# A change to a kernel

A Trainium2 kernel in raw Bass. Each change is traced through the code before it is run; then its result is given, and at the end why.

## The inputs

From the reference program:

~~~python
kernel_name = 'mk_metaformer_d2_conv_nchw128_r2_895375'
~~~

The reference program's inputs, by name, type and shape:

~~~text
x: float32 [8, 64, 112, 112]
L0_conv_wq: float32 [32, 64]
L0_conv_wk: float32 [32, 64]
L0_conv_wv: float32 [32, 64]
L0_conv_wo: float32 [64, 32]
L0_conv_bn_gamma: float32 [64]
L0_conv_bn_beta: float32 [64]
L0_conv_bn_mean: float32 [64]
L0_conv_bn_var: float32 [64]
L0_ffn_router_w: float32 [64, 8]
L0_ffn_router_b: float32 [8]
L0_ffn_expert_w: float32 [8, 64, 64]
L0_ffn_expert_b: float32 [8, 64]
L1_conv_pos: float32 [1, 64, 8, 8]
L1_conv_W_in: float32 [64, 256]
L1_conv_conv_w: float32 [128, 4]
L1_conv_conv_b: float32 [128]
L1_conv_W_xproj: float32 [128, 36]
L1_conv_W_dt: float32 [4, 128]
L1_conv_b_dt: float32 [128]
L1_conv_A_log: float32 [128, 16]
L1_conv_Dp: float32 [128]
L1_conv_W_out: float32 [128, 64]
L1_ffn_gate_w: float32 [32, 64]
L1_ffn_gate_b: float32 [32]
L1_ffn_weight1: float32 [32, 65, 256]
L1_ffn_weight2: float32 [32, 257, 64]
~~~

## The kernel

This version passes the check below. Parts that the changes do not touch are left out, as marked.

~~~python
from contextlib import ExitStack
import concourse.bass as bass
from concourse import mybir
F32 = mybir.dt.float32
BF16 = mybir.dt.bfloat16
U32 = mybir.dt.uint32
ALU = mybir.AluOpType
ACT = mybir.ActivationFunctionType
AX = mybir.AxisListType
P = 128
C = 64
WIN = 7
WT = WIN * WIN
WP = 64
NE = 8
WS = 8
ST = WS * WS
CONV = 4
NS = 16
RK = 4
DI = 128
EC = 32
HID = 256
TOPK = 8
BANK = 512
SLOTS = 2
RESET = 1.0e15
BIG = 1.0e30
UNIT = 16
TILES = 2 * UNIT
RA = 4
RH = 8
RC = 8
SMALL = 17
TAKEN = -3.0e38
def banks(n):
    return [(a, min(a + BANK, n)) for a in range(0, n, BANK)]
def program(nc, x, wq, wk, wv, wo, gamma, beta, mean, var, router_w, router_b, expert_w, expert_b,
            pos, w_in, conv_w, conv_b, w_xproj, w_dt, b_dt, a_log, d_skip, w_out,
            gate_w, gate_b, weight1, weight2, out, x2, x3, logits, tokens):
    B, _, H, W = x.shape
    HW = H * W
    NP = B // 2
    TA = WIN * W
    NWA = W // WIN
    SA = H // WIN
    TB = WS * W
    NWB = W // WS
    SB = H // WS
    NCH = TB // P
    def pairs(t):
        return t.rearrange("(k i) c h w -> k (i c) (h w)", i=2)
    x_v, out_v = pairs(x), pairs(out)
    with ExitStack() as top:
        def sbuf(name, shape, dt=F32, on=top):
            return on.enter_context(nc.sbuf_tensor(name, shape, dt))
        def psum(name, shape, dt=F32, on=top):
            return on.enter_context(nc.psum_tensor(name, shape, dt))
        phase_sems = []
        def new_sem(name, turn=0):
            handle = nc.alloc_semaphore(name=name)
            phase_sems.append(handle)
            if turn:
                nc.sync.sem_inc(handle, turn)
            return handle
        def end_phase():
            nc.clear_and_free_semaphores(phase_sems)
            phase_sems.clear()
            nc.all_engine_barrier()
        def new_sems(name, n=SLOTS, turn=0):
            return [new_sem(f"{name}{i}", turn) for i in range(n)]
        ident = sbuf("ident", [P, P])
        center = sbuf("center", [P, P])
# ... lines 74 to 101 left out
        w_exp = sbuf("w_exp", [P, NE // 2, C], on=own)
        b_exp = sbuf("b_exp", [2 * NE, P], on=own)
        with ExitStack() as st:
# ... lines 105 to 120 left out
            acts = new_sem("setup_acts")
            prods = new_sem("setup_prods")
            dves = new_sem("setup_dves")
            loads = []
            for i in range(2):
                c0 = C * i
                loads += [
                    (wq2[:, i, :], wq), (wv2[:, i, :], wv),
                    (w_router[c0:c0 + C, NE * i:NE * i + NE], router_w),
                    (w_exp[c0:c0 + C, :, :], expert_w.rearrange("(p e) d c -> e d p c", e=2)[i]),
                    (pos_t[c0:c0 + C, :], pos.rearrange("a c h w -> (a c) (h w)")),
                    (w_in_t[c0:c0 + C, :], w_in),
                    (w_gate[c0:c0 + C, EC * i:EC * i + EC], gate_w.rearrange("e c -> c e")),
                    (b_gate[EC * i:EC * i + EC, :], gate_b.rearrange("(e a) -> e a", a=1)),
                ]
                loads.append((b_exp[NE * i:NE * i + NE, c0:c0 + C], expert_b))
            for n, v in enumerate((gamma, beta, mean, var)):
                loads.append((bn_row[:, n, :], v.partition_broadcast(P)))
            for b in range(4):
                for m in range(4):
                    loads.append((decay[:, b, m:m + 1], a_log.rearrange("(b j) (m n) -> b m j n", j=32, n=4)[b, m]))
            loads += [
                (wk_t[:, :], wk), (wo_t[:, :], wo.rearrange("o m -> m o")),
                (b_router[:, :], router_b.partition_broadcast(P)),
                (taps[:, :, :].rearrange("p d k -> p (d k)"), conv_w.rearrange("d k -> (d k)").partition_broadcast(P)),
                (conv_bias[:, :], conv_b.rearrange("(c a) -> c a", a=1)),
                (wx2[:, 0:2 * NS], w_xproj[:, RK:]), (wx2[:, 2 * NS:], w_xproj[:, RK:]), (wx4[:, :], w_xproj[:, 0:RK].rearrange("d r -> r d")),
                (wdt[:, :], w_dt), (dt_bias[:, :], b_dt.rearrange("(c a) -> c a", a=1)),
                (skip_col[:, :], d_skip.rearrange("(c a) -> c a", a=1)),
                (w_out_t[:, :], w_out),
            ]
            with nc.Block() as block:
                @block.sync
                def _(sp):
                    sp.wait_ge(zeroed, 7)
                    for dst, src in loads:
                        with nc.allow_non_contiguous_dma(reason="small weights, once"):
                            sp.dma_start(dst, src).then_inc(loaded, 16)
                    sp.wait_ge(loaded, 16 * len(loads))
                @block.gpsimd
                def _(pool):
                    g = nc.gpsimd
                    n = [0]
                    def link(ins):
                        n[0] += 1
                        ins.then_inc(masks, 1)
                        pool.wait_ge(masks, n[0])
                    def mark(t, pattern, base=0):
                        link(g.affine_select(out=t, in_=t, compare_op=ALU.not_equal, fill=1.0, base=base,
                                             pattern=pattern, channel_multiplier=1))
# ... lines 171 to 181 left out
                def _(act):
                    act.wait_ge(zeroed, 10)
                    act.wait_ge(loaded, 16 * len(loads))
                    nc.scalar.activation(inv_row[:], bn_row[:, 3, :], ACT.Ln, bias=eps_bn[:]).then_inc(acts, 1)
                    act.wait_ge(acts, 1)
                    nc.scalar.activation(inv_row[:], inv_row[:], ACT.Exp, scale=-0.5).then_inc(acts, 1)
                    nc.scalar.activation(decay[:], decay[:], ACT.Exp).then_inc(acts, 1)
                @block.tensor
                def _(pe):
                    pe.wait_ge(loaded, 16 * len(loads))
                    nc.tensor.matmul(pq[:, 0:C], wq2[:].rearrange("m i c -> m (i c)"), wk_t[:],
                                     start=True, stop=True).then_inc(prods, 1)
                    nc.tensor.matmul(pv[:, 0:C], wv2[:].rearrange("m i c -> m (i c)"), wo_t[:],
                                     start=True, stop=True).then_inc(prods, 1)
                    nc.tensor.matmul(pd[:, 0:DI], wx4[:], wdt[:], start=True, stop=True).then_inc(prods, 1)
                @block.vector
                def _(dve):
# ... lines 199 to 209 left out
                    def link(ins):
                        n[0] += 1
                        ins.then_inc(dves, 1)
                        dve.wait_ge(dves, n[0])
# ... lines 214 to 232 left out
        def phase_a():
            HALF = SA // SLOTS
            with ExitStack() as st:
                def sb(name, shape, dt=F32):
                    return [sbuf(f"{name}{i}", shape, dt, st) for i in range(SLOTS)]
# ... lines 238 to 246 left out
                x1 = sb("a_x1", [P, TA])
# ... lines 248 to 258 left out
                gates_d = nc.dram_tensor("d_gates", [SLOTS, 2 * NE, TA], F32, kind="Internal").ap()
                pa = [psum(f"a_pa{i}", [P, 2 * BANK], F32, st) for i in range(SLOTS)]
                pb = [psum(f"a_pb{i}", [P, 2 * BANK], F32, st) for i in range(SLOTS)]
                def sems(name, turn=1):
                    return new_sems("a_" + name, SLOTS, turn)
                pads_zero = new_sem("a_pads")
                x_loaded, stored = sems("loaded", 16), sems("stored", 16)
                xc_ready, sq_ready, var_ready, ln_ready, rstd_ready = (sems(n) for n in ("xc", "sq", "var", "ln", "rstd"))
                xw_ready = sems("xw", 2)
                t_ready, ts_ready, score_ready, max_ready, sub_ready, exp_ready, sum_ready, rec_ready, prob_ready = (
                    sems(n) for n in ("t", "ts", "score", "max", "sub", "exp", "sum", "rec", "prob"))
                tr_ready, pt_ready, v_ready, vw_ready, o_ready, x1_ready = (
                    sems(n) for n in ("tr", "pt", "v", "vw", "o", "x1"))
                xc2_ready, sq2_ready, var2_ready, ln2_ready, rstd2_ready, xn_ready = (
                    sems(n) for n in ("xc2_", "sq2_", "var2_", "ln2_", "rstd2_", "xn"))
                rout_ready, expl_ready, gtr_ready, gt_ready = (sems(n) for n in ("rout", "expl", "gtr", "gt"))
                small = sems("small", SMALL)
                xg_ready, copied, gates_stored = sems("xg", NE), sems("copied", 32), sems("gst", 16)
                gate_in = new_sems("a_gatein", NE, 16)
                acc_ready, res_ready = sems("acc"), sems("res")
                nc.all_engine_barrier()
                def win(t):
                    return t[:].rearrange("p (r w c) -> p r w c", r=WIN, c=WIN)
                def by_win(t):
                    return t[:, :, 0:WT].rearrange("p w (r c) -> p r w c", r=WIN)
                T = NP * HALF
                def halves(eng, half):
                    half(0, 1, None, None)
                    with eng.Fori(1, T) as it:
                        half(1, it, 0, it)
                        half(0, it + 1, 1, it)
                    half(1, T, 0, T)
                    half(None, None, 1, T)
                with nc.Block() as block:
                    @block.sync
                    def _(sp):
                        def load(s, k, j, it):
                            sp.wait_ge(x1_ready[s], it)
                            sp.dma_start(xt[s][:], x_v[k, :, bass.ds((j * SLOTS + s) * TA, TA)]).then_inc(x_loaded[s], 16)
                        def store(s, it):
                            sp.wait_ge(res_ready[s], it + 1)
                            sp.dma_start(x2[:, bass.ds(((it - 1) * SLOTS + s) * TA, TA)], res[s][:]).then_inc(stored[s], 16)
                        def copies(s, it):
                            sp.wait_ge(xn_ready[s], it + 1)
                            for i in range(2):
                                src = xn[s][C * i:C * i + C, :]
                                for e in range(2):
                                    sp.dma_start(xd[2 * s + i][C * e:C * e + C, :], src).then_inc(copied[s], 16)
                        def gates(m, im):
                            own_no, other_no = 16 * im + 16, im + m
                            if not isinstance(im, int):
                                own_no, other_no = sp.snap(own_no), sp.snap(other_no)
                            sp.wait_ge(gt_ready[m], im + 1)
                            sp.dma_start(gates_d[m], gt[m][:]).then_inc(gates_stored[m], 16)
                            sp.wait_ge(acc_ready[1 - m], other_no)
                            sp.wait_ge(gates_stored[m], own_no)
                            for x in range(NE):
                                r0 = NE * (x % 2) + 2 * (x // 2)
                                src = gates_d[m, r0:r0 + 2, :].unsqueeze(1).broadcast_to([2, C, TA])
                                sp.dma_start(xg[x][:], src).then_inc(gate_in[x], 16)
                        load(0, 0, 0, 1)
                        load(1, 0, 0, 1)
                        load(0, 0, 1, 2)
                        copies(0, 1)
                        gates(0, 1)
                        load(1, 0, 1, 2)
                        copies(1, 1)
                        store(0, 1)
# ... lines 327 to 346 left out
                            sp.wait_ge(stored[s], 16 * (T + 1))
                    @block.gpsimd
                    def _(pool):
                        for s in range(SLOTS):
                            nc.gpsimd.memset(xw[s][:], 0.0).then_inc(pads_zero, 1)
                            nc.gpsimd.memset(pr[s][:], 0.0).then_inc(pads_zero, 1)
                        def half(s, it, m, im):
                            if m is None:
                                return
                            pool.wait_ge(copied[m], 64 * im + 32)
                            for x in range(NE):
                                pool.wait_ge(gate_in[x], 32 * im + 16 * m)
                                nc.gpsimd.tensor_tensor(xg[x][:], xd[2 * m + x % 2][:], xg[x][:], ALU.mult).then_inc(xg_ready[m], 1)
                        halves(pool, half)
                    @block.scalar
                    def _(act):
                        a = nc.scalar.activation
                        def half(s, it, m, im):
                            if m is not None:
                                act.wait_ge(small[m], SMALL * im + 3)
                                a(ex[m][:], lg[m][:], ACT.Exp).then_inc(expl_ready[m], 1)
                            if s is not None:
                                act.wait_ge(xc_ready[s], it + 1)
                                a(sq[s][:], pa[s][:, 0:TA], ACT.Square).then_inc(sq_ready[s], 1)
                                act.wait_ge(var_ready[s], it + 1)
                                a(sq[s][:], pb[s][:, 0:TA], ACT.Ln, bias=eps_6[:]).then_inc(ln_ready[s], 1)
                                act.wait_ge(ln_ready[s], it + 1)
                                a(sq[s][:], sq[s][:], ACT.Exp, scale=-0.5).then_inc(rstd_ready[s], 1)
                            if m is not None:
                                act.wait_ge(gtr_ready[m], im + 1)
                                a(gt[m][:].rearrange("g (r w) -> g r w", r=WIN),
                                  pb[m][0:2 * NE, 0:WIN * P].rearrange("g (r w) -> g r w", r=WIN)[:, :, 0:W], ACT.Copy).then_inc(gt_ready[m], 1)
                            if s is not None:
                                act.wait_ge(t_ready[s], it + 1)
                                a(ts[s][:].rearrange("p w t -> p (w t)"), pb[s][:, 0:NWA * WP], ACT.Copy).then_inc(ts_ready[s], 1)
                                act.wait_ge(sub_ready[s], it + 1)
                                a(pr[s][:, :, 0:WT], pr[s][:, :, 0:WT], ACT.Exp).then_inc(exp_ready[s], 1)
                                act.wait_ge(tr_ready[s], it + 1)
                                a(pt[s][:].rearrange("p w t -> p (w t)"), pb[s][:, 0:NWA * WP], ACT.Copy).then_inc(pt_ready[s], 1)
                                act.wait_ge(xc2_ready[s], it + 1)
                                a(sq[s][:], pa[s][:, 0:TA], ACT.Square).then_inc(sq2_ready[s], 1)
                                act.wait_ge(var2_ready[s], it + 1)
                                a(sq[s][:], pb[s][:, 0:TA], ACT.Ln, bias=eps_bn[:]).then_inc(ln2_ready[s], 1)
                                act.wait_ge(ln2_ready[s], it + 1)
                                a(sq[s][:], sq[s][:], ACT.Exp, scale=-0.5).then_inc(rstd2_ready[s], 1)
# ... lines 392 to 395 left out
                    def _(dve):
# ... lines 397 to 399 left out
                        bias = b_router[0:W, :].unsqueeze(1).broadcast_to(shape)
                        def half(s, it, m, im):
                            if s is not None:
                                score = pa[s][:].rearrange("p (w t) -> p w t", t=WP)[:, :, 0:WT]
# ... lines 404 to 406 left out
                            def chain(n):
                                dve.wait_ge(small[m], SMALL * im + n)
                            if m is not None:
                                dve.wait_ge(rout_ready[m], im + 1)
                                v.tensor_tensor(lg[m][:], pa[m][0:W, 0:2 * WIN * NE].rearrange("p (r e) -> p r e", e=NE), bias,
                                                ALU.add).then_inc(small[m], 1)
# ... lines 413 to 421 left out
                                v.tensor_tensor(o1[m][:], cd[m][:], wide, ALU.is_equal).then_inc(small[m], 1)
                                dve.wait_ge(expl_ready[m], im + 1)
                                chain(6)
                                v.scalar_tensor_tensor(lg[m][:], o1[m][:], -BIG, lg[m][:], ALU.mult, ALU.add).then_inc(small[m], 1)
# ... lines 426 to 451 left out
                            if s is not None:
# ... lines 453 to 463 left out
                                v.tensor_tensor(vw[s][:], pa[s][:, 0:NWA * WP].rearrange("p (w t) -> p w t", t=P),
                                                shift[:].unsqueeze(1).broadcast_to([P, NWA // 2, P]), ALU.add).then_inc(vw_ready[s], 1)
                                dve.wait_ge(o_ready[s], it + 1)
                                v.tensor_tensor(win(x1[s]), by_win(pb[s][:].rearrange("p (w t) -> p w t", t=WP)), win(xt[s]),
                                                ALU.add).then_inc(x1_ready[s], 1)
                                dve.wait_ge(rstd2_ready[s], it + 1)
                                v.tensor_tensor(xn[s][:], pa[s][:, 0:TA], sq[s][:], ALU.mult).then_inc(xn_ready[s], 1)
                            if m is not None:
                                dve.wait_ge(acc_ready[m], im + 1)
                                dve.wait_ge(stored[m], 16 * im)
                                v.tensor_tensor(res[m][:], pa[m][:, 0:TA], x1[m][:], ALU.add).then_inc(res_ready[m], 1)
                        dve.wait_ge(pads_zero, 2 * SLOTS)
                        halves(dve, half)
                    @block.tensor
                    def _(pe):
                        mm = nc.tensor.matmul
                        def strip(dst, weight, src):
                            for a, b in banks(TA):
                                last = mm(dst[:, a:b], weight, src[:, a:b], start=True, stop=True)
                            return last
                        def half(s, it, m, im):
                            def experts(pair):
                                pe.wait_ge(xg_ready[m], NE * im + 2 * pair + 2)
                                for a, b in banks(TA):
                                    for i in range(2):
                                        mm(pa[m][C * i:C * i + C, a:b], w_exp[:, pair, :], xg[2 * pair + i][:, a:b],
                                           start=(pair == 0), stop=False)
                            if s is not None:
                                pe.wait_ge(x_loaded[s], 16 * it + 16)
                                pe.wait_ge(res_ready[s], it)
                                strip(pa[s], center[:], xt[s]).then_inc(xc_ready[s], 1)
                                pe.wait_ge(sq_ready[s], it + 1)
                                strip(pb[s], average[:], sq[s]).then_inc(var_ready[s], 1)
                            if m is not None:
                                pe.wait_ge(small[m], SMALL * im + SMALL)
                                for r in range(WIN):
                                    last = mm(pb[m][0:2 * NE, r * P:r * P + W], o1[m][:, 2 * r:2 * r + 2, :].rearrange("p i e -> p (i e)"),
                                              ident[0:W, 0:W], start=True, stop=True)
                                last.then_inc(gtr_ready[m], 1)
                            if s is not None:
                                pe.wait_ge(xw_ready[s], 2 * it + 2)
                                for a, b in banks(NWA * WP):
                                    last = mm(pb[s][:, a:b], w_qk[:], xw[s][:].rearrange("p w t -> p (w t)")[:, a:b],
                                              start=True, stop=True)
                                last.then_inc(t_ready[s], 1)
                                pe.wait_ge(pads_zero, 2 * SLOTS)
                                pe.wait_ge(ts_ready[s], it + 1)
                                for w in range(NWA):
                                    for i in range(2):
                                        r = slice(C * i, C * i + C)
                                        last = mm(pa[s][r, w * WP:w * WP + WT], ts[s][r, w, :], xw[s][r, w, 0:WT],
                                                  start=True, stop=True)
                                last.then_inc(score_ready[s], 1)
                            if m is not None:
                                experts(0)
# ... lines 519 to 538 left out
                                    for i in range(2):
                                        last = mm(pb[s][C * i:C * i + C, w * WP:w * WP + WT], vw[s][h, q, C * i:C * i + C],
                                                  pt[s][h, q, WP * i:WP * i + WT], start=True, stop=True)
                                last.then_inc(o_ready[s], 1)
                            if m is not None:
                                experts(2)
                            if s is not None:
                                pe.wait_ge(x1_ready[s], it + 1)
                                strip(pa[s], center[:], x1[s]).then_inc(xc2_ready[s], 1)
                                pe.wait_ge(sq2_ready[s], it + 1)
                                strip(pb[s], average[:], sq[s]).then_inc(var2_ready[s], 1)
                            if m is not None:
                                pe.wait_ge(gt_ready[m], im + 1)
                                experts(3)
                                for a, b in banks(TA):
                                    last = mm(pa[m][:, a:b], b_exp[:], gt[m][:, a:b], start=False, stop=True)
                                last.then_inc(acc_ready[m], 1)
                            if s is not None:
                                pe.wait_ge(xn_ready[s], it + 1)
                                for r in range(WIN):
                                    last = mm(pa[s][0:W, r * 2 * NE:(r + 1) * 2 * NE], xn[s][:, r * W:(r + 1) * W], w_router[:],
                                              start=True, stop=True)
                                last.then_inc(rout_ready[s], 1)
                        pe.wait_ge(pads_zero, 2 * SLOTS)
                        halves(pe, half)
        def phase_b():
            N = NP * SB
            HH = UNIT
            START = ("xc", "var", "conv", "z", "pre", "xp")
            EVEN = ("xc", "var", "conv", "pre", "xp", "z", "out")
            ODD = ("xc2", "var2", "conv", "pre", "xp", "z", "lgp", "tok")
            FINAL = ("out", "xc2", "var2", "lgp", "tok")
            NEXT = ("conv", "pre", "xp", "z")
            FIRST_TURN = [(0, n) for n in EVEN if n != "out"] + [(1, n) for n in NEXT]
            TURN = [(0, n) for n in EVEN] + [(1, n) for n in ODD]
            LAST_TURN = [(0, n) for n in NEXT + ("out",)] + [(1, n) for n in ("xc2", "var2", "lgp", "tok")]
            MIDDLE, FIRST, ALMOST, LAST = "middle", "first", "almost", "last"
            HALF = TB // 2
            SL = NWB * (CONV - 1 + ST)
            assert N >= 4
            def spot(i, name, it, kind):
                if kind == FIRST:
                    return len(START) + FIRST_TURN.index((i, name))
                if kind == LAST:
                    return len(START) + len(FIRST_TURN) + len(TURN) * (N - 2) + LAST_TURN.index((i, name))
                return len(TURN) * it + (len(START) + len(FIRST_TURN) - 2 * len(TURN) + TURN.index((i, name)))
            def spot_final(name):
                return len(START) + len(FIRST_TURN) + len(TURN) * (N - 2) + len(LAST_TURN) + FINAL.index(name)
            rows_d = nc.dram_tensor("d_rows", [2, 2 * NS, TB], F32, kind="Internal").ap()
            dt_d = nc.dram_tensor("d_dt", [2, P, TB], F32, kind="Internal").ap()
            dtu_d = nc.dram_tensor("d_dtu", [2, P, TB], F32, kind="Internal").ap()
            with ExitStack() as st:
                def sb(name, shape, dt=F32):
                    return sbuf("b_" + name, shape, dt, st)
                def ring(name, n):
                    return [sb(f"{name}{i}", [P, TB]) for i in range(n)]
                def sem(name, turn=1):
                    return new_sem("b_" + name, turn)
                def sems(name, n=2, turn=1):
                    return [sem(f"{name}{i}", turn) for i in range(n)]
                xt = sb("x", [P, TB])
# ... lines 600 to 635 left out
                pb_done, bt_spread, folded = (sem(n, 8) for n in ("pb", "spread", "fold"))
                sq2_ready, rstd2_ready, xl_ready = (sem(n) for n in ("sq2", "rstd2", "xl"))
                nc.all_engine_barrier()
                def win(t):
                    return t[:, 0:TB].rearrange("p (r w c) -> p r w c", r=WS, c=WS)
                def seqs(t):
                    return t[:, 0:TB].rearrange("p (w r c) -> p r w c", r=WS, c=WS)
                def half(t, k):
                    return t[:, HALF * k:HALF * k + HALF]
                def bank(t, k):
                    return t[:, BANK * k:BANK * k + HALF]
                def steps(t):
                    return t.rearrange("p (w t) -> p w t", t=ST)[:, :, 1:ST]
                tokens_v = tokens.rearrange("(i r p) c -> i p r c", i=2, p=P)
                def unit_no(i, it):
                    return it * 2 + i
                def tile_no(i, t, it):
                    return it * TILES + (UNIT * i + t + 1)
                def row_no(i, row, it):
                    return it * 8 + (4 * i + row + 1)
                def half_no(i, t, k, it):
                    return it * (2 * TILES) + (2 * UNIT * i + 2 * t + k + 1)
                def b_no(i, t, it):
                    return it * (TILES - 8) + ((UNIT - 4) * i + t - t // 4)
                def turns(unit):
                    def run(eng):
                        for i in range(2):
                            unit(i, 1, FIRST)
                        with eng.Fori(2, N - 1) as it:
                            for i in range(2):
                                unit(i, it, MIDDLE)
                        for it, kind in ((N - 1, ALMOST), (N, LAST)):
                            for i in range(2):
                                unit(i, it, kind)
                    return run
                with nc.Block() as block:
                    @block.sync
                    def _(sp):
                        def load_dts(b, par):
                            src = dt_d[par, 32 * b:32 * b + 32, :].unsqueeze(1).broadcast_to([32, 4, TB])
                            sp.dma_start(dts[b][:], src).then_inc(dts_in[b], 16)
                        def load_dus(b, par):
                            src = dtu_d[par, 32 * b:32 * b + 32, :].unsqueeze(1).broadcast_to([32, 4, TB])
                            sp.dma_start(dus[b][:], src).then_inc(dus_in[b], 16)
                        def load_bt(m, par):
                            src = rows_d[par, 4 * m:4 * m + 4, :].unsqueeze(0).broadcast_to([32, 4, TB])
                            sp.dma_start(bt[m % 2][:], src).then_inc(bt_in[m % 2], 16)
                        def load_ct(m, par):
                            src = rows_d[par, NS + 4 * m:NS + 4 * m + 4, :].unsqueeze(0).broadcast_to([32, 4, TB])
                            sp.dma_start(ct[m % 2][:], src).then_inc(ct_in[m % 2], 16)
                        def shift_seq(o):
                            sp.wait_ge(seq_ready, 2 * o + 1)
                            for i in range(2):
                                flat = seq[i][:].rearrange("p w t -> p (w t)")
                                sp.dma_start(flat[C * (1 - i):C * (1 - i) + C, 0:SL - 2],
                                             flat[C * i:C * i + C, 2:SL]).then_inc(shifted, 16)
                        def store_rows(par):
                            sp.dma_start(rows_d[par, :, :], rows[par][0:2 * NS, :]).then_inc(rows_stored[par], 16)
                        def store_dt(par, o):
                            sp.wait_ge(dt_ready, o)
                            sp.dma_start(dt_d[par, :, :], dtb[:]).then_inc(dt_stored[par], 16)
                        def store_dtu(par, o):
                            sp.wait_ge(dtu_ready, o)
                            sp.dma_start(dtu_d[par, :, :], soft[:]).then_inc(dtu_stored[par], 16)
                        def store_tokens(p):
                            for i in range(2):
                                sp.dma_start(tokens_v[i, :, bass.ds(p * NCH, NCH), :],
                                             tok[:].rearrange("p (n i c) -> p n i c", i=2, c=C)[:, :, i, :]).then_inc(tok_stored, 16)
                        def unit(i, it, kind):
# ... lines 705 to 709 left out
                            if i == 1 and kind in (FIRST, MIDDLE):
                                sp.dma_start(xt[:], x2[:, bass.ds((it + 1) * TB, TB)]).then_inc(x_loaded, 16)
                            if i == 0 and kind != FIRST:
                                sp.dma_start(xr[:], x2[:, bass.ds((it - 2) * TB, TB)]).then_inc(xr_loaded, 16)
# ... lines 714 to 751 left out
                            if i == 1 and kind != FIRST:
# ... lines 753 to 755 left out
                                store_tokens(it - 2)
                        sp.dma_start(xt[:], x2[:, 0:TB]).then_inc(x_loaded, 16)
                        sp.wait_ge(made, START.index("xc") + 2)
                        sp.dma_start(xt[:], x2[:, TB:2 * TB]).then_inc(x_loaded, 16)
                        shift_seq(1)
                        store_dt(0, 2)
# ... lines 762 to 784 left out
                    @block.gpsimd
                    def _(pool):
                        def products(j, o):
                            pool.wait_ge(l_ready, o)
                            nc.gpsimd.tensor_tensor(dtb[:], dtb[:], soft[:], ALU.add).then_inc(dt_ready, 1)
                            pool.wait_ge(dt_ready, o)
                            nc.gpsimd.tensor_tensor(soft[:], dtb[:], u[j][:], ALU.mult).then_inc(dtu_ready, 1)
                        def norm(c, o):
                            pool.wait_ge(rstd_ready, o + 1)
                            pool.wait_ge(moved, c + 2)
                            nc.gpsimd.tensor_tensor(xc[:], xc[:], sq[:], ALU.mult).then_inc(xn_ready, 1)
                        def final_norm(c, q):
                            pool.wait_ge(rstd2_ready, q + 1)
                            pool.wait_ge(moved, c + 2)
                            nc.gpsimd.tensor_tensor(xl[:], xl[:], sq2[:], ALU.mult).then_inc(xl_ready, 1)
                        def sequences(c, o, last):
                            pool.wait_ge(xn_ready, o + 1)
                            if c is not None:
                                pool.wait_ge(made, c + 2)
                                pool.wait_ge(hc_done, last)
                            for i in range(2):
                                q = slice(C * i, C * i + C)
                                if i:
                                    pool.wait_ge(seq_ready, 2 * o)
                                nc.gpsimd.tensor_tensor(seq[i][q, :, CONV - 1:].rearrange("p w (r c) -> p r w c", c=WS), win(xc)[q],
                                                        pos_t[q].rearrange("p (r c) -> p r c", c=WS).unsqueeze(2).broadcast_to([C, WS, NWB, WS]),
                                                        ALU.add).then_inc(seq_ready, 1)
                            pool.wait_ge(seq_ready, 2 * o + 1)
                        def inputs(i, m, it):
                            if m == 0:
                                pool.wait_ge(dus_in[0], 16 * unit_no(i, it))
                            pool.wait_ge(bt_in[m % 2], it * 64 + (32 * i + 16 * (m // 2)))
                            pool.wait_ge(folded, row_no(i, m, it) - 4)
                            nc.gpsimd.tensor_tensor(hh[4 * m][:], dus[0][:], bt[m % 2][:], ALU.mult).then_inc(pb_done, 1)
                        def unit(i, it, kind):
                            more = not (kind == LAST and i == 1)
                            for t in range(UNIT):
# ... lines 822 to 825 left out
                                if t % 4 == 0:
                                    pool.wait_ge(ct_in[t // 4 % 2], it * 64 + (32 * i + 16 * (t // 8)))
                                pool.wait_ge(h_done, half_no(i, t, 1, it))
                                nc.gpsimd.tensor_tensor(hh[t][:], hh[t][:], ct[t // 4 % 2][:], ALU.mult).then_inc(hc_done, 1)
# ... lines 830 to 850 left out
                        def move(c, dst, func=ACT.Copy, rows=P, **more):
                            act.wait_ge(made, c + 2)
                            a(dst, ww[0:rows, 0:TB], func, **more).then_inc(moved, 1)
                        def softplus_start(c):
                            act.wait_ge(made, c + 2)
                            a(soft[:], ww[:, 0:TB], ACT.Abs, bias=dt_bias[:]).then_inc(abs_ready, 1)
                            a(dtb[:], ww[:, 0:TB], ACT.Relu, bias=dt_bias[:]).then_inc(moved, 1)
                        def softplus_end(o):
                            act.wait_ge(abs_ready, o)
                            a(soft[:], soft[:], ACT.Exp, scale=-1.0).then_inc(e_ready, 1)
                            act.wait_ge(e_ready, o)
                            a(soft[:], soft[:], ACT.Ln, bias=one_col[:]).then_inc(l_ready, 1)
                        def norm_start(c, o):
                            act.wait_ge(seq_ready, 2 * o - 1)
                            act.wait_ge(made, c + 2)
                            a(sq[:], ww[:, 0:TB], ACT.Square).then_inc(sq_ready, 1)
                            a(xc[:], ww[:, 0:TB], ACT.Copy).then_inc(moved, 1)
                        def norm_end(c):
                            act.wait_ge(made, c + 2)
                            a(sq[:], ww[:, 0:TB], ACT.Ln, bias=eps_6[:]).then_inc(moved, 1)
                            act.wait_ge(moved, c + 2)
                            a(sq[:], sq[:], ACT.Exp, scale=-0.5).then_inc(rstd_ready, 1)
                        def final_start(c, o):
                            act.wait_ge(xl_ready, o)
                            act.wait_ge(made, c + 2)
                            a(sq2[:], ww[:, 0:TB], ACT.Square).then_inc(sq2_ready, 1)
                            a(xl[:], ww[:, 0:TB], ACT.Copy).then_inc(moved, 1)
                        def final_end(c):
                            act.wait_ge(made, c + 2)
                            a(sq2[:], ww[:, 0:TB], ACT.Ln, bias=eps_bn[:]).then_inc(moved, 1)
                            act.wait_ge(moved, c + 2)
                            a(sq2[:], sq2[:], ACT.Exp, scale=-0.5).then_inc(rstd2_ready, 1)
                        def silus(i, it, kind, o):
                            if kind == LAST and i == 1:
                                act.wait_ge(moved, spot(0, "z", it, kind) + 2)
                            else:
                                c = spot(i, "conv", it, kind)
                                act.wait_ge(skip_ready, o - 1)
                                move(c, u[1 - i][:], ACT.Silu, bias=conv_bias[:])
                                act.wait_ge(moved, c + 1)
                            a(gate[i][:], gate[i][:], ACT.Silu).then_inc(gate_ready, 1)
                            nc.scalar.preload_act_table_set("natural_log_exp_and_others")
# ... lines 893 to 953 left out
                        def inputs(t, i, it):
                            if t < 4:
                                dve.wait_ge(dus_in[t], 16 * unit_no(i, it))
                            if t % 4 == 1:
                                dve.wait_ge(bt_spread, row_no(i, t // 4, it))
                                dve.wait_ge(folded, row_no(i, t // 4, it) - 4)
                            v.tensor_tensor(hh[t][:], dus[t % 4][:], bb[:, 0:TB], ALU.mult).then_inc(b_done, 1)
                        def scan(t, i, it):
                            if t % 4:
                                dve.wait_ge(b_done, b_no(i, t, it))
                            else:
                                dve.wait_ge(pb_done, row_no(i, t // 4, it))
                            for k in range(2):
                                dve.wait_ge(a_done, half_no(i, t, k, it))
                                v.tensor_tensor_scan(half(hh[t], k), bank(aa, k), half(hh[t], k), 0.0,
                                                     ALU.mult, ALU.add).then_inc(h_done, 1)
                        def scan_before(t, i, it):
                            if t:
                                scan(t - 1, i, it)
                            elif i:
                                scan(UNIT - 1, 0, it)
                            else:
                                scan(UNIT - 1, 1, it - 1)
                        def gated(j, row, o):
                            dve.wait_ge(folded, row)
                            dve.wait_ge(gate_ready, o)
                            v.tensor_tensor(yz[j][:], yy[:, 0:TB], gate[j][:], ALU.mult).then_inc(yz_ready, 1)
                        def residual(c, q):
                            dve.wait_ge(made, c + 2)
                            dve.wait_ge(x3_stored, 16 * q)
                            dve.wait_ge(xr_loaded, 16 * q)
                            v.tensor_tensor(win(x3s), seqs(ww), win(xr), ALU.add).then_inc(moved, 1)
                        def unit(i, it, kind):
                            for t in range(UNIT):
                                if t % 4:
                                    inputs(t, i, it)
                                if not (kind == FIRST and i == 0 and t == 0):
                                    scan_before(t, i, it)
                                if t == 5 and not (kind == FIRST and i == 0):
                                    gated(1 - i, row_no(i, 0, it) - 1, unit_no(i, it) - 1)
                                if t == 14 and i == 0 and kind != FIRST:
                                    residual(spot(0, "out", it, kind), it - 1)
# ... lines 996 to 1003 left out
                        def strip(c, weight, src, rows=slice(0, P)):
                            pe.wait_ge(moved, c + 1)
                            for lo, hi in banks(TB):
                                last = mm(ww[rows, lo:hi], weight, src[:, lo:hi], start=True, stop=True)
                            last.then_inc(made, 1)
                        def windows(c, src, weights, shifts):
                            pe.wait_ge(moved, c + 1)
                            for lo, hi in banks(TB):
                                for n, (weight, shift) in enumerate(zip(weights, shifts)):
                                    last = mm(ww[:, lo:hi], weight, src[:, lo // ST:hi // ST, shift:shift + ST],
                                              start=(n == 0), stop=(n == len(weights) - 1))
                            last.then_inc(made, 1)
                        def conv(c, i, o):
                            pe.wait_ge(shifted, 32 * o)
                            windows(c, seq[i], [w_conv[:, i, k, :] for k in range(CONV // 2)], range(CONV // 2))
                        def gate_in(c, i):
                            windows(c, seq[i], [w_z[:, i, :]], [CONV - 1])
                        def norm_start(c, o):
                            pe.wait_ge(x_loaded, 16 * o)
                            strip(c, center[:], xt)
                        def norm_end(c, o):
                            pe.wait_ge(sq_ready, o + 1)
                            strip(c, average[:], sq)
                        def skip_start(i, o):
                            pe.wait_ge(yz_ready, o - 1)
                            for lo, hi in banks(TB):
                                last = mm(yy[:, lo:hi], skip[:], u[i][:, lo:hi], start=True, stop=False)
                            last.then_inc(skip_ready, 1)
                        def spread_row(row, i, it):
                            pe.wait_ge(b_done, b_no(i, 4 * row - 1, it) if row else b_no(i, UNIT - 1, it) - (UNIT - 4))
                            for k, (lo, hi) in enumerate(banks(TB)):
                                q = slice(2 * NS * k, 2 * NS * k + NS)
                                last = mm(bb[:, lo:hi], spread_b[q, row, :], rows[i][q, lo:hi], start=True, stop=True)
                            last.then_inc(bt_spread, 1)
                        def fold_row(row, done):
                            pe.wait_ge(hc_done, done)
                            for lo, hi in banks(TB):
                                for b in range(4):
                                    last = mm(yy[32 * b:32 * b + 32, lo:hi], fold[:], hh[4 * row + b][:, lo:hi],
                                              start=False, stop=(row == 3))
                            last.then_inc(folded, 1)
                        def out_proj(c, o):
                            pe.wait_ge(yz_ready, o)
                            pe.wait_ge(moved, c + 1)
                            for lo, hi in banks(TB):
                                for i in range(2):
                                    last = mm(ww[C * i:C * i + C, lo:hi], w_out_t[:], yz[i][:, lo:hi], start=True, stop=True)
                            last.then_inc(made, 1)
                        def final_start(c):
                            strip(c, center[:], x3s)
                        def final_end(c, q):
                            pe.wait_ge(sq2_ready, q + 1)
                            strip(c, average[:], sq2)
                        def final_products(c, q):
                            pe.wait_ge(xl_ready, q + 1)
                            strip(c, w_gate[:], xl, rows=slice(0, 2 * EC))
                        def transposes(c):
                            pe.wait_ge(moved, c + 1)
                            for n in range(NCH):
                                last = nc.tensor.transpose(ww[:, n * P:(n + 1) * P], xl[:, n * P:(n + 1) * P], ident[:])
                            last.then_inc(made, 1)
# ... lines 1065 to 1117 left out
        def phase_c():
            IMG = min(4, B)
            R = IMG * EC
            CK = TB if HW // TB % 2 == 0 else TB // 2
            NK = HW // CK
            with ExitStack() as st:
                def sb(name, shape, dt=F32):
                    return sbuf("c_" + name, shape, dt, st)
                def sem(name, turn=0):
                    return new_sem("c_" + name, turn)
# ... lines 1128 to 1162 left out
                DV = 6 + TOPK
# ... lines 1164 to 1199 left out
                        def _(pool):
                            pool.wait_ge(idx_ready, tile + 1)
                            for n in range(TOPK):
                                nc.gpsimd.indirect_dma_start(out=rows[:, n, :], out_offset=None, in_=tokens,
                                                             in_offset=bass.IndirectOffsetOnAxis(ap=idx[:, n:n + 1], axis=0)).then_inc(gathered, 16)
                        @block.scalar
                        def _(act):
                            a = nc.scalar.activation
                            act.wait_ge(neg_ready, tile + 1)
                            a(gt[:], lt[:], ACT.Exp, bias=neg[:], accum_out=tot[:]).then_inc(exp_ready, 1)
                            a(p8[:], top[:], ACT.Exp, bias=neg[:]).then_inc(e8_ready, 1)
                            act.wait_ge(h_ready, tile + 1)
                            a(hid[:].rearrange("p e b -> p (e b)"), ph[:, 0:2 * EC * IMG], ACT.Gelu).then_inc(gelu_ready, 1)
# ... lines 1213 to 1227 left out
                            def link(ins):
                                n[0] += 1
                                ins.then_inc(chain, 1)
                                dve.wait_ge(chain, n[0])
# ... lines 1232 to 1302 left out
_INS = ['x', 'L0_conv_wq', 'L0_conv_wk', 'L0_conv_wv', 'L0_conv_wo', 'L0_conv_bn_gamma', 'L0_conv_bn_beta',
# ... lines 1304 to 1307 left out
def kernel(**inputs):
# ... lines 1309 to 1313 left out
    args = [nc.dram_tensor(f"in_{name}", arrays[f"in_{name}"].shape, F32, kind="ExternalInput").ap() for name in _INS]
    b, c, h, w = arrays["in_x"].shape
    out = nc.dram_tensor("out", [b, c, h, w], F32, kind="ExternalOutput").ap()
    x2 = nc.dram_tensor("x2", [2 * c, b // 2 * h * w], F32, kind="Internal").ap()
    x3 = nc.dram_tensor("x3", [2 * c, b // 2 * h * w], F32, kind="Internal").ap()
    logits = nc.dram_tensor("logits", [2 * EC, b // 2 * h * w], F32, kind="Internal").ap()
    tokens = nc.dram_tensor("tokens", [b * h * w, C], F32, kind="Internal").ap()
# ... lines 1321 to 1324 left out
~~~

## The check

Each version is built for the chip and then run in the instruction-level simulator with its race detector on. The run must end, and the outputs must be finite and agree with the reference within bounds. A version can fail by a data race, a semaphore race, a deadlock, NaN or inf, wrong values, a read of memory that it has not written, or a refusal by the build. The simulator fills memory that was never written with NaN and refuses most reads of bytes that still belong to an earlier tile.

## Change 1, to the kernel above

~~~diff
--- before.py
+++ after.py
@@ -127,7 +127,6 @@
                 loads += [
                     (wq2[:, i, :], wq), (wv2[:, i, :], wv),
                     (w_router[c0:c0 + C, NE * i:NE * i + NE], router_w),
-                    (w_exp[c0:c0 + C, :, :], expert_w.rearrange("(p e) d c -> e d p c", e=2)[i]),
                     (pos_t[c0:c0 + C, :], pos.rearrange("a c h w -> (a c) (h w)")),
                     (w_in_t[c0:c0 + C, :], w_in),
                     (w_gate[c0:c0 + C, EC * i:EC * i + EC], gate_w.rearrange("e c -> c e")),
@@ -140,6 +139,8 @@
                 for m in range(4):
                     loads.append((decay[:, b, m:m + 1], a_log.rearrange("(b j) (m n) -> b m j n", j=32, n=4)[b, m]))
             loads += [
+                (w_exp[:, 0, :], expert_w[0:2].rearrange("e d c -> d e c")), (w_exp[:, 1, :], expert_w[2:4].rearrange("e d c -> d e c")),
+                (w_exp[:, 2, :], expert_w[4:6].rearrange("e d c -> d e c")), (w_exp[:, 3, :], expert_w[6:8].rearrange("e d c -> d e c")),
                 (wk_t[:, :], wk), (wo_t[:, :], wo.rearrange("o m -> m o")),
                 (b_router[:, :], router_b.partition_broadcast(P)),
                 (taps[:, :, :].rearrange("p d k -> p (d k)"), conv_w.rearrange("d k -> (d k)").partition_broadcast(P)),
@@ -273,7 +274,7 @@
                     sems(n) for n in ("xc2_", "sq2_", "var2_", "ln2_", "rstd2_", "xn"))
                 rout_ready, expl_ready, gtr_ready, gt_ready = (sems(n) for n in ("rout", "expl", "gtr", "gt"))
                 small = sems("small", SMALL)
-                xg_ready, copied, gates_stored = sems("xg", NE), sems("copied", 32), sems("gst", 16)
+                xg_ready, copied, gates_stored = sems("xg", NE), sems("copied", 16), sems("gst", 16)
                 gate_in = new_sems("a_gatein", NE, 16)
                 acc_ready, res_ready = sems("acc"), sems("res")
                 nc.all_engine_barrier()
@@ -302,8 +303,7 @@
                             sp.wait_ge(xn_ready[s], it + 1)
                             for i in range(2):
                                 src = xn[s][C * i:C * i + C, :]
-                                for e in range(2):
-                                    sp.dma_start(xd[2 * s + i][C * e:C * e + C, :], src).then_inc(copied[s], 16)
+                                sp.dma_start(xd[2 * s + i][:], src.unsqueeze(1).broadcast_to([C, 2, TA])).then_inc(copied[s], 16)
                         def gates(m, im):
                             own_no, other_no = 16 * im + 16, im + m
                             if not isinstance(im, int):
@@ -314,7 +314,7 @@
                             sp.wait_ge(gates_stored[m], own_no)
                             for x in range(NE):
                                 r0 = NE * (x % 2) + 2 * (x // 2)
-                                src = gates_d[m, r0:r0 + 2, :].unsqueeze(1).broadcast_to([2, C, TA])
+                                src = gates_d[m, r0:r0 + 2, :].unsqueeze(0).broadcast_to([C, 2, TA])
                                 sp.dma_start(xg[x][:], src).then_inc(gate_in[x], 16)
                         load(0, 0, 0, 1)
                         load(1, 0, 0, 1)
@@ -353,7 +353,7 @@
                         def half(s, it, m, im):
                             if m is None:
                                 return
-                            pool.wait_ge(copied[m], 64 * im + 32)
+                            pool.wait_ge(copied[m], 32 * im + 16)
                             for x in range(NE):
                                 pool.wait_ge(gate_in[x], 32 * im + 16 * m)
                                 nc.gpsimd.tensor_tensor(xg[x][:], xd[2 * m + x % 2][:], xg[x][:], ALU.mult).then_inc(xg_ready[m], 1)
@@ -482,6 +482,10 @@
                                 last = mm(dst[:, a:b], weight, src[:, a:b], start=True, stop=True)
                             return last
                         def half(s, it, m, im):
+                            def warm(n, src):
+                                if s is not None and m is not None:
+                                    for _ in range(n):
+                                        mm(pb[m][:, 0:BANK], center[:], src[:, 0:BANK], start=True, stop=True)
                             def experts(pair):
                                 pe.wait_ge(xg_ready[m], NE * im + 2 * pair + 2)
                                 for a, b in banks(TA):
@@ -500,12 +504,15 @@
                                     last = mm(pb[m][0:2 * NE, r * P:r * P + W], o1[m][:, 2 * r:2 * r + 2, :].rearrange("p i e -> p (i e)"),
                                               ident[0:W, 0:W], start=True, stop=True)
                                 last.then_inc(gtr_ready[m], 1)
+                                pe.wait_ge(gt_ready[m], im + 1)
+                                warm(2, xt[s] if s is not None else None)
                             if s is not None:
                                 pe.wait_ge(xw_ready[s], 2 * it + 2)
                                 for a, b in banks(NWA * WP):
                                     last = mm(pb[s][:, a:b], w_qk[:], xw[s][:].rearrange("p w t -> p (w t)")[:, a:b],
                                               start=True, stop=True)
                                 last.then_inc(t_ready[s], 1)
+                                warm(1, xt[s])
                                 pe.wait_ge(pads_zero, 2 * SLOTS)
                                 pe.wait_ge(ts_ready[s], it + 1)
                                 for w in range(NWA):
@@ -545,14 +552,16 @@
                             if s is not None:
                                 pe.wait_ge(x1_ready[s], it + 1)
                                 strip(pa[s], center[:], x1[s]).then_inc(xc2_ready[s], 1)
+                            if m is not None:
+                                experts(3)
+                            if s is not None:
                                 pe.wait_ge(sq2_ready[s], it + 1)
                                 strip(pb[s], average[:], sq[s]).then_inc(var2_ready[s], 1)
                             if m is not None:
-                                pe.wait_ge(gt_ready[m], im + 1)
-                                experts(3)
                                 for a, b in banks(TA):
                                     last = mm(pa[m][:, a:b], b_exp[:], gt[m][:, a:b], start=False, stop=True)
                                 last.then_inc(acc_ready[m], 1)
+                                warm(1, x1[s] if s is not None else None)
                             if s is not None:
                                 pe.wait_ge(xn_ready[s], it + 1)
                                 for r in range(WIN):
~~~

### Trace

1. Hunks in order.
- Setup: two `w_exp` loads (rows `c0:c0+C`) go, and four `w_exp[:, p, :]` loads from `expert_w[2p:2p+2]` in "d e c" order come in.
- `copied` starts at 16 instead of 32.
- `copies`: one broadcast DMA per `i` replaces two into `xd[2*s+i]`.
- `gates`: the source broadcast becomes `[C, 2, TA]`.
- Pool waits for `32*im+16` on `copied[m]`.
- PE: a new `warm` writes `pb[m]` bank 0.
- PE: `gt_ready` wait moved up, followed by `warm(2, xt[s])`.
- PE: `warm(1, xt[s])` after `t_ready`.
- PE: `experts(3)` moves before the `sq2_ready` wait, and `warm(1, x1[s])` follows `acc_ready`.

2. Sizes. `NCH = TB // P` with TB = 8W, windows of 7 and the two-bank PSUM tiles fit W = 112. That gives TA = 784, NWA = 16, NWA*WP = 1024 and WIN*P = 896. `src[:, 0:BANK]` is columns 0..511 of 784, in bounds, and the output is 512 fp32, one bank. `pa` and `pb` take 2*2 + 2*2 = 8 banks, with no growth.

3. Do weights, features and gates agree on the row order? The old row was 64e+d. The new weight source [64, 2, 64] is streamed in order into 128 rows, so row 2d+e holds expert 2p+e, input d. `src.unsqueeze(1).broadcast_to([C, 2, TA])` gives row 2c+e = `xn` channel c of image i. `unsqueeze(0).broadcast_to([C, 2, TA])` gives row 2c+e = gate r0+e. With x = 5, r0 = 8+4 = 12, meaning image 1, experts 4 and 5. PE uses `w_exp[:, 2, :]` with `xg[5]` for i = 1, which is pair 2. All three agree. `b_exp` with `gt` keeps its own order, and only the contraction order of the expert sum changes.

4. Are the DMA shapes legal? The destination is `[128, 784]` and the SBUF source is [64, 2, 784] with a step of 0 in dim 1. The Trainium skill's DMA page warns about a non-leading SBUF dim that steps whole partitions; here that dim steps 0, and the page allows a source to repeat. The destination names its 128 rows once each through dim 0. Taking k from slowest dims 64 and 128 gives 16 engines, 4 source channels (8 rows) each, matching 8 destination rows. Unequal ranks are accepted by `dma_start`: `load_dts` sends [32, 4, TB] into 128 rows. The weight loads have contiguous last dims.

5. `loaded` counts. Every waiter uses `16 * len(loads)`, so a list two entries longer adjusts itself. All 128 rows and 4 pairs of `w_exp` are written before phase A.

6. `copied` counts. Start 16, plus 2*16 per trip: 48 after trip 1, 80 after trip 2, 16+32T at the end. Pool asks 32*1+16 = 48, 80, 32T+16. Each wait needs every increment of its trip. Can the next trip's increments fill an earlier wait? `copies(s, it+1)` needs `xn_ready[s]`, which DVE produces after `acc_ready[s]` of the previous trip, which PE raises after all eight xg products, and Pool made those after its `copied` wait. That chain also protects `xd` and `xn` against overwriting. Lines 327 to 346 of the sync stream are left out; a further wait on `copied` there cannot be checked.

7. Can the earlier `gt_ready` wait deadlock? In half(1, 1, 0, 1), PE raises `gtr_ready[0]` to 2, then waits `gt_ready[0] >= 2`. ACT first does `expl_ready`, Square, Ln and Exp for s; these need `small`, `xc_ready` and `var_ready`, all supplied before this point. Then comes gt. Nothing later on PE is needed. A middle trip is the same. In half(None, None, 1, T) the s steps vanish and `warm` emits nothing. With m None the block is skipped.

8. Does `warm(2)` collide on `pb[m]`? It covers all partitions, where the gate transposes covered 16 rows. The previous user half ended with ACT's Ln read of `pb[m]`; then `ln2_ready`, Exp, `rstd2_ready`, DVE, `xn_ready`, and PE waited on `xn_ready`. DVE's last read is closed by `x1_ready`. The gate read by ACT is closed by the new `pe.wait_ge(gt_ready[m], im + 1)`. `pb[m]` has no accumulation open, since the experts accumulate in `pa[m]`, so cleared bits do no harm.

9. Operands of the warm matmuls. `xt[s]` was awaited through `x_loaded[s]`. Its reload waits for `x1_ready[s]`, which DVE raises after `o_ready[s]`, a later PE matmul; the TensorE page says matmuls complete in program order. The second warm follows `t_ready` and writes `pb[m]`, while ACT reads `pb[s]`, other banks. `x1[s]` was awaited through `x1_ready[s]`, and its next write needs a later `o_ready[s]`.

10. The last warm follows `acc_ready`. DVE reads `pa[m]` and `x1[m]` for `res`, not `pb[m]`. The next half's `strip(pb[s'])` on the same tile is also PE, so its data overwrites the filler before `var_ready`. After the final full half, only `pb[1]` gets the gate transposes. Closed.

11. `experts(3)` before the `sq2_ready` wait. It needs `xg_ready[m] >= 8*im+8`. Pool needs `gate_in[6]` and `gate_in[7]`, issued in the same sync loop as those `experts(2)` needed, with no intervening wait. The printed prologue has `gates(0, 1)` before `copies(1, 1)`, so nothing depends on the delayed var2. The `pa[m]` group stays start at pair 0, then adds, then `b_exp` with stop; the `pb[s]` strip lies in other banks. The final matmul reads `gt[m]` after the moved wait. Parts of half (519 to 538) are left out, but the diff leaves them unchanged.

12. Weighing. The row permutation is consistent in all three places, the counts match, and no wait became circular. The riskiest new access is the full-height warm write to `pb[m]` after the gate read, closed by `pe.wait_ge(gt_ready[m], im + 1)` and the earlier `xn_ready` wait. The remaining doubt is the unseen sync lines and the mixed-rank SBUF broadcast. The forecast is a pass.

Verdict before the run: it passes the check (chance of passing: 90 in 100).

### Result

The version passed the check.

## Why change 1 passed

A near version failed with a data race:

~~~text
RaceCondition: Single-core race (core 0)
READ(a_x1) without proper synchronization with prior op WRITE(a_x1) that updates a_loaded1 to 48, but this READ only waited on a_loaded1 >= 32 since its last clear or decrement (11 increments before that are not counted). The prior op is SDMA packets on HWDGE queue of SP (qSPDynamicHW) engines 0,1,2,3,4,5,6,7,8,9,10,11,12,13,14,15 (#66 on engine 0).
Prior Instruction I-365 :  SP DMACopy wait:S[a_x11]>=2 out=[dt.float32@a_x1_set:[[784, 128], [1, 784]]] in=[dt.float32@in_x_set+2352:[[12544, 128], [1, 784]]] queue=qSPDynamicHW mode=Copy oob_is_err=True cce_op=AluOpType.bypass single_packet=False ant_dge_precooked=True  update:S[a_loaded1]+=16
[cut]
~~~

From that version to this one:

~~~diff
--- before.py
+++ after.py
@@ -483,8 +483,8 @@
                             return last
                         def half(s, it, m, im):
-                            def warm(n):
+                            def warm(n, src):
                                 if s is not None and m is not None:
                                     for _ in range(n):
-                                        mm(pb[m][:, 0:BANK], center[:], xt[s][:, 0:BANK], start=True, stop=True)
+                                        mm(pb[m][:, 0:BANK], center[:], src[:, 0:BANK], start=True, stop=True)
                             def experts(pair):
                                 pe.wait_ge(xg_ready[m], NE * im + 2 * pair + 2)
@@ -506,5 +506,5 @@
                                 last.then_inc(gtr_ready[m], 1)
                                 pe.wait_ge(gt_ready[m], im + 1)
-                            warm(2)
+                                warm(2, xt[s] if s is not None else None)
                             if s is not None:
                                 pe.wait_ge(xw_ready[s], 2 * it + 2)
@@ -513,5 +513,5 @@
                                               start=True, stop=True)
                                 last.then_inc(t_ready[s], 1)
-                                warm(1)
+                                warm(1, xt[s])
                                 pe.wait_ge(pads_zero, 2 * SLOTS)
                                 pe.wait_ge(ts_ready[s], it + 1)
@@ -562,5 +562,5 @@
                                     last = mm(pa[m][:, a:b], b_exp[:], gt[m][:, a:b], start=False, stop=True)
                                 last.then_inc(acc_ready[m], 1)
-                            warm(1)
+                                warm(1, x1[s] if s is not None else None)
                             if s is not None:
                                 pe.wait_ge(xn_ready[s], it + 1)
~~~

The easiest place to break is the last filler matmul, issued after `acc_ready`. By then PE has passed `pe.wait_ge(x1_ready[s], it + 1)`, and that same semaphore value releases the sync queue's reload: `sp.wait_ge(x1_ready[s], it)`, then the DMA into `xt[s]`.

The near version read `xt[s]` there. Its message shows I-365 waiting for `a_x11` >= 2 (`x1_ready[1]`), writing `a_x1` from offset 2352 = 3*784, which is `load(1, 0, 1, 2)`, and raising `a_loaded1` to 48. The read had waited only for 32, which is `16 * it + 16` at it = 1. The part of the message shown does not print the reader. The wait for 32 places it at s = 1, it = 1, and the only operand that the repair changes is that of the last warm, so it is the last warm of half(1, 1, 0, 1).

This version passes `x1[s]` instead. PE has waited for it, and DVE rewrites it only after a later `o_ready[s]`, raised by a later PE matmul. The first two fills may still read `xt[s]`: they come before this trip's `o_ready[s]`, hence before DVE can raise `x1_ready[s]`. Their writes to `pb[m]` are kept apart from ACT's gate read by `pe.wait_ge(gt_ready[m], im + 1)`.

The rule, from the code and the message: a matmul's read must be ordered against the reload of its buffer, here by a wait. The Trainium skill's TensorE page supplies in-order matmul completion.

The trace in hindsight. The forecast was right. Step 9 decided it: it ties the `xt[s]` reload to `x1_ready[s]` and a later `o_ready[s]` for the early fills, and treats the last fill's `x1[s]` separately. Step 12 ranked the `pb[m]` write above this read, though the near version failed on the read. Step 2 inferred W = 112; the message's 784 and 12544 = 112*112 confirm it. The pass settles the mixed-rank SBUF broadcast for the builder and simulator only; on a chip it is not run. Steps 6 and 11 left the omitted sync and PE lines open; the pass shows no fault there in the simulated run.

To carry over. When filler matmuls are added, check each call's operand against the semaphore that releases its buffer for reload: a buffer safe to read before `x1_ready[s]` can be raised is not safe after it.
